# A change to a kernel

A Trainium2 kernel in raw Bass for eight cores. Each change is traced through the code before it is run; then its result is given, and at the end why.

## The inputs

From the reference program:

~~~python
kernel_name = 'mk_recurrent_d2_jaxref_r8_a1a90c'
~~~

The reference program's inputs, by name, type and shape, before any split over the cores:

~~~text
L0_attn_x: float32 [4, 1024, 128]
L0_attn_g1: float32 [128]
L0_attn_b1: float32 [128]
L0_attn_Wqkv_a: float32 [128, 384]
L0_attn_bqkv_a: float32 [384]
L0_attn_Wp_a: float32 [128, 128]
L0_attn_bp_a: float32 [128]
L0_attn_Wqkv_s: float32 [128, 384]
L0_attn_bqkv_s: float32 [384]
L0_attn_Wo_s: float32 [128, 128]
L0_attn_bo_s: float32 [128]
L0_attn_Wo: float32 [128, 128]
L0_attn_bo: float32 [128]
L0_attn_gm: float32 [128]
L0_attn_bm: float32 [128]
L0_attn_W1: float32 [128, 512]
L0_attn_b1m: float32 [512]
L0_attn_W2: float32 [512, 128]
L0_attn_b2m: float32 [128]
L0_ffn_W_fc: float32 [512, 128]
L0_ffn_ln_w: float32 [512]
L0_ffn_ln_b: float32 [512]
L0_ffn_W_proj: float32 [128, 512]
L1_attn_wq: float32 [1024, 128]
L1_attn_wk: float32 [1024, 128]
L1_attn_wv: float32 [1024, 128]
L1_attn_wo: float32 [128, 1024]
L1_ffn_w_gate: float32 [352, 128]
L1_ffn_w_up: float32 [352, 128]
L1_ffn_w_down: float32 [128, 352]
~~~

## The kernel

This version passes the check below. Parts that the changes do not touch are left out, as marked.

~~~python
from contextlib import ExitStack
import numpy as np
import concourse.bass as bass
from concourse import mybir
F32 = mybir.dt.float32
F32R = mybir.dt.float32r
BF16 = mybir.dt.bfloat16
I32 = mybir.dt.int32
ALU = mybir.AluOpType
ACT = mybir.ActivationFunctionType
X = mybir.AxisListType.X
NB, L, C = 1, 1024, 128
NCORES, NSEQ = 8, 4
P = 128
T = L // P
# ... lines 16 to 22 left out
WIN_SCALE = float(np.float32(1) / np.sqrt(np.float32(E0)))
L1_SCALE = float(E1) ** -0.5
NEG = -1e30
LN_EPS = 1e-5
C_ID, C_KLE, C_JGT, C_BLK, C_CAUS, C_SELA, C_SELB, C_HM, C_HMS, C_H4, C_PICK = (
    0, 128, 256, 384, 512, 768, 896, 1024, 1032, 1040, 1044)
C_N = 1046
W_QKVA, W_QKVS, W_PA, W_OS, W_O, W_1, W_2, W_FC, W_PROJ = 0, 384, 768, 896, 1024, 1152, 1664, 2176, 2688
W_N = 3200
V_G1, V_B1, V_BQA, V_BKA, V_BQS, V_BKS, V_BPA, V_BOS, V_GM, V_BM, V_B1M, V_LNW, V_LNB = (
    0, 1, 2, 3, 4, 5, 6, 7, 8, 9, 10, 14, 18)
V_N = 22
R_BV, R_BO, R_B2 = 0, 256, 384
R_N = 512
JOBS = (
    [("xaT", "a", 0), ("ka", "v", 1), ("qa", "v", 2), ("ks", "a", 3)]
    + [(f"KT{t}", "av"[t % 2], t) for t in range(4)]
    + [("qs", "a", 0)]
    + [(f"QT{t}", "av"[t % 2], (t + 1) % 4) for t in range(4)]
    + [("xnT", "v", 1), ("v0", "v", 3), ("v1", "v", 2),
     ("sumT0", "a", "b4"), ("mixed0", "v", "b0"), ("sumT1", "a", "b5")]
    + [("fT_00", "a", "b1"), ("fT_10", "a", "b2"), ("mixed1", "v", "b3"), ("fT_20", "v", "b6"), ("fT_30", "v", "b7")]
    + [(f"fT_{f}1", "aavv"[f], ("b1", "b2", "b6", "b7")[f]) for f in range(FB)]
    + [("ffn0", "a", "b4"), ("hT0", "v", "b0"), ("ffn1", "a", "b5"), ("hT1", "v", "b3")]
    + [(f"w1_{f}0", "a", ("b1", "b2", "b6", "b7")[f]) for f in range(FB)]
    + [(f"w1_{f}1", "a", ("b4", "b5", "b1", "b2")[f]) for f in range(FB)]
    + [("mlp0", "v", "b0"), ("mlp1", "v", "b3"), ("x1T0", "a", "b0"), ("x1T1", "a", "b3")]
)
JOB = {name: k for k, (name, _, _) in enumerate(JOBS)}
def drained_count(k):
    return sum(1 for _, e, _ in JOBS[:k + 1] if e == JOBS[k][1])
def banks_of(k):
    where = JOBS[k][2]
    return (int(where[1]),) if isinstance(where, str) else (2 * where, 2 * where + 1)
def before_on_banks(k):
    last = {max((i for i in range(k) if n in banks_of(i)), default=None) for n in banks_of(k)}
    return sorted(last - {None})
class Signal:
    def __init__(self, sem, per_seq, before=0):
        self.sem, self.per_seq, self.before = sem, per_seq, before
    def __call__(self, b, count):
        return self.sem, b * self.per_seq + (self.before + count)
TQ = T // 2
SLOTS = (3, 2, 1, 0)
WIDTH = [2 * P * (j + 1) for j in range(TQ)]
P_AT = [sum(WIDTH[:j]) for j in range(TQ)]
GROUPS = (((4, 2), (5, 2)), ((6, 3), (2, 1)), ((7, 3), (3, 1)), ((0, 0),), ((1, 0),))
NG = len(GROUPS)
NPT = 3
# ... lines 72 to 78 stand in the diff
def v_tiles_of(i):
    return range(V_AHEAD + 2 * (i - 1), V_AHEAD + 2 * i) if 1 <= i <= (V_ALL - V_AHEAD) // 2 else range(0)
def ring_order():
    uses = [("k", 0, 0), ("k", 0, 1), ("q", 0)]
    for i in range(NPAIR + 2):
        p, r, more = i - 1, i - 2, i + 1 < NPAIR
        pair = 0 <= p < NPAIR
        uses += [("rd", r), ("t", r, 3, 0)] if r >= 0 else []
        uses += [("t", p, 0, 0)] if pair else []
        uses += [("k", i + 1, 1)] if more else []
        uses += [("out", 1)] if r == NPAIR - 1 else []
        uses += [("t", p, 1, 0), ("t", p, 1, 1)] if pair else []
        uses += [("v", m) for m in range(4)] if i == 0 else []
        uses += [("out", 0)] if r == NPAIR // 2 - 1 else []
        uses += [("t", p, 2, 0), ("t", p, 2, 1)] if pair else []
        uses += [("q", i + 1), ("k", i + 1, 0)] if more else []
        uses += [("t", p, 0, 1)] if pair else []
        uses += [("v", m) for m in range(4, V_AHEAD)] if i == 0 else []
        uses += [("t", p, 4, 1), ("t", p, 4, 0), ("t", p, 3, 1)] if pair else []
        uses += [("v", m) for m in v_tiles_of(i)]
        uses += [("x", name) for name in X_AT.get(i, ())]
    return uses
VPAD = 24 + 32 * H0
RING = ring_order()
RING_AT = {use: at for at, use in enumerate(RING)}
RING_BANKS = (4, 5, 7)
T_ORDER = ((0, 1, 2, 4, 3), (1, 2, 0, 4, 3))
HALF = TQ // 2 * FI
WN = 2 * 3 * P + FI
FP4_STEPS = 18
FP4_BEFORE = 4
def program(nc, x, head_w, wv_t, wo_t, wtab, vtab, rtab, ctab, w_gate, w_up, w_down, out):
    with ExitStack() as ctx:
        def sb(name, shape, dt=F32):
            return ctx.enter_context(nc.sbuf_tensor(name, shape, dt))
        def sem(name):
            return ctx.enter_context(nc.semaphore(name))
        def sig(name, per_seq, before=0):
            return Signal(sem(name), per_seq, before)
        cst = sb("cst", [P, C_N])
        vec = sb("vec", [P, V_N])
        row = sb("row", [P, R_N])
        ident = cst[:, C_ID:C_ID + P]
        hmask = cst[:, C_HM:C_HM + HH]
        hmask_s = cst[:, C_HMS:C_HMS + HH]
        gmask = cst[:, C_H4:C_H4 + GH]
        ident_b = sb("ident_b", [P, P], BF16)
        causal_b = sb("causal_b", [P, 2 * P], BF16)
        sel = [cst[:, C_SELA:C_SELA + P], cst[:, C_SELB:C_SELB + P]]
# ... lines 128 to 140 left out
        xn = sb("xn", [P, T, C])
        xa = sb("xa", [P, T, C])
        tmp = sb("tmp", [P, T, C])
# ... lines 144 to 149 left out
        x1 = sb("x1", [P, T, C])
# ... lines 151 to 153 left out
        wnat = xn[:, 0:2 * 3, :].rearrange("p (k t) c -> p k t c", k=2)
        wdn_rest = sb("wdn_rest", [P, FI - 2 * P])
        wstage = ((xn[:, :, :].rearrange("p t c -> p (t c)"), slice(0, T * C)), (wdn_rest[:, :], slice(T * C, WN)))
# ... lines 157 to 177 left out
        rd_wide = tmp[:, TQ:T, :].rearrange("p t (h e) -> p t h e", h=2)
        qsc = sb("qsc", [P, 2, 4 * (WN // QB)])
        sg = x1[:, :, :].rearrange("p t c -> p (t c)")[:, 0:2 * FI].rearrange("p (k n) -> p k n", k=2)
        qfm = [w[:, k * GH:(k + 1) * GH, :] for k in range(2) for w in (x1, s0, gate)]
# ... lines 182 to 207 left out
        if True:
            def sb1(name, shape, dt=F32):
                return ctx.enter_context(nc.sbuf_tensor(name, shape, dt))
            kT_hi, kT_lo = ([sb1(f"kT_{part}{k}", [P, L], F32R) for k in range(2)] for part in ("hi", "lo"))
            qT_hi, qT_lo = ([sb1(f"qT_{part}{k}", [P, TQ * P], F32R) for k in range(2)] for part in ("hi", "lo"))
# ... lines 213 to 215 left out
            fa, fs, fy, fz0, fz1 = (sb1(f"fp4_{k}", [P, WN]) for k in "asyzw")
# ... lines 217 to 229 left out
        rdT, xqT = (hw_flat[:, k * 512:(k + 1) * 512] for k in range(2, 4))
        xnq = xa[:, TQ:T, :]
        xdq = xa[:, 0:TQ, :]
        x1q = s0[:, 0:TQ, :]
# ... lines 234 to 342 left out
        xnq_ready = sem("xnq_ready")
        x1q_ready = sem("x1q_ready")
# ... lines 345 to 392 left out
        def _(sp):
# ... lines 394 to 408 left out
            sp.dma_start(xn[:, 6:8, :].rearrange("p t c -> p (t c)"), w_down[:, 0:2 * P]).then_inc(wstage_in, 16)
# ... lines 410 to 414 left out
        def _(pool):
# ... lines 416 to 424 left out
            def rstd(b, k, dst, src):
                pool.wait_ge(*stat_in(b, k + 1))
                pool.tensor_tensor(dst, src, mhalf[:, :], ALU.pow).then_inc(rstd_out.sem, 1)
# ... lines 428 to 434 left out
            pool.tensor_scalar(wq, wq, WIN_SCALE, 0.0, ALU.mult, ALU.add).then_inc(wq_scaled, 1)
# ... lines 436 to 444 left out
            for b in range(NB):
                pool.wait_ge(row_in, 16)
                drained(pool, b, "xaT")
                pool.tensor_tensor(xa[:, :, :], xn[:, :, :], row[:, R_BO:R_BO + C].unsqueeze(1)
                                   .broadcast_to([P, T, C]), ALU.add).then_inc(xb_ready.sem, 1)
# ... lines 450 to 476 left out
                def state_sum(n):
                    if n == 1:
                        pool.wait_ge(*kv_out(b, 2))
                        pool.tensor_copy(state[:, 1, :], tmp[:, 0, :]).then_inc(state_step.sem, 1)
                    else:
                        pool.wait_ge(*state_step(b, n - 1))
                        pool.tensor_tensor(state[:, n, :], state[:, n - 1, :], tmp[:, n - 1, :], ALU.add)\
                            .then_inc(state_step.sem, 1)
                def lin_values(n):
                    if n < 5:
                        pool.wait_ge(*win_pv(b, T - 1 if n < 2 else T))
                    else:
                        pool.wait_ge(*lin_pv(b, n - 4))
                    pool.tensor_copy(pad_heads(lin_pad[n % 5]), val[:, n, C:2 * C].rearrange("p (h e) -> p h e", e=E0))\
                        .then_inc(lin_padded.sem, 1)
                def lin_mask(n):
                    pool.wait_ge(*lin_raw(b, n + 1))
                    to = am[(4 * n + 3) % 8]
                    pool.tensor_tensor(to, to, cst[:, C_KLE:C_KLE + P].unsqueeze(1).broadcast_to([P, GH, P]), ALU.mult)\
                        .then_inc(lin_own.sem, 1)
                pad_values(0)
                for n in range(T):
                    for u in range(4 * n, 4 * n + 3):
                        win_mask(u)
                    if n + 1 < T:
                        pad_values(n + 1)
                    win_mask(4 * n + 3)
                    if n == 4:
                        pool.wait_ge(*scan_out(b, 4))
                        pool.tensor_tensor(z2[:, :], z0[:, :], qf[:, :], ALU.mult).then_inc(den_in.sem, 1)
                    elif n == 6:
                        pool.wait_ge(*den_rec(b, 1))
                        pool.tensor_copy(lin_rd, z1[:, P:2 * P].rearrange("p (t h) -> p t h", h=H0).unsqueeze(3)
                                         .broadcast_to([P, T, H0, E0])).then_inc(den_wide.sem, 1)
                    if n in (1, 2, 3, 5, 6, 7):
                        mask_queries(n - 1 - (n > 4))
                for n in range(5):
                    lin_values(n)
                state_sum(1)
                for n in range(T):
                    lin_mask(n)
                    if n + 2 < T:
                        state_sum(n + 2)
                    if n < 2:
                        mask_queries(n + 6)
                    if 5 <= n + 4 < T:
                        lin_values(n + 4)
                    if n == 5:
                        rstd(b, 2, hst[:, 4, :], hst[:, 3, :])
                for a in range(2):
                    rstd_half(3 + a, a)
                pick = [cst[:, C_PICK + k:C_PICK + k + 1] for k in range(2)]
                fown = [0]
                def flink(ins):
                    fown[0] += 1
# ... lines 532 to 540 stand in the diff
                    size = (WN, TQ * C, HALF, HALF)[part]
                    nb = WN // QB
                    fa_, fs_, fy_ = fa[:, 0:size], fs[:, 0:size], fy[:, 0:size]
                    b3 = lambda ap: ap.rearrange("p (n q) -> p n q", q=QB)
                    scale = lambda k: qsc[:, k, part * nb:part * nb + size // QB].unsqueeze(2)\
                        .broadcast_to([P, size // QB, QB])
                    if n == 0:
                        pool.wait_ge(fp4_abs, 2 * (part + 1))
                        pool.wait_ge(fp4_scale, part + 1)
                        flink(pool.tensor_tensor(b3(fa_), b3(fa_), scale(1), ALU.mult))
                    elif n == 1:
                        flink(pool.tensor_tensor(b3(fs_), b3(fs_), scale(0), ALU.mult))
                    elif n == 2:
                        flink(pool.tensor_scalar(fy_, fa_, 0.25, None, ALU.is_gt))
                    elif n < FP4_STEPS - 1:
                        op = fp4_chain[n - 3]
                        if op == "double":
                            flink(pool.tensor_tensor(fz0[:, 0:size], fz0[:, 0:size], fz0[:, 0:size], ALU.add))
                        elif op == "add":
                            flink(pool.tensor_tensor(fz0[:, 0:size], fz0[:, 0:size], fz1[:, 0:size], ALU.add))
                        elif op == "sum":
                            flink(pool.tensor_tensor(fy_, fy_, fz0[:, 0:size], ALU.add))
                        elif op == "step":
                            flink(pool.tensor_tensor(fy_, fy_, fz1[:, 0:size], ALU.add))
                        else:
                            flink(pool.tensor_scalar((fz0 if n == 3 else fz1)[:, 0:size], fa_, op, None, ALU.is_gt))
                    else:
                        dst = wdq if part == 0 else (
                            xdq if part == 1 else hh[:, (part - 2) * 2:(part - 1) * 2, :]).rearrange("p t n -> p (t n)")
                        pool.tensor_tensor(dst, fy_, fs_, ALU.mult).then_inc(fp4_done, 1)
                for n in range(FP4_STEPS):
                    if n == FP4_BEFORE:
# ... lines 573 to 583 stand in the diff
        def _(act):
            act.dma_start(vec[:, :], vtab).then_inc(vec_in, 16)
            act.dma_start(cst[:, :], ctab).then_inc(cst_in, 16)
            act.dma_start(wts[:, 0:W_PA], wtab[:, 0:W_PA]).then_inc(qkv_in, 16)
            act.dma_start(row[:, :], rtab.partition_broadcast(P)).then_inc(row_in, 16)
            act.wait_ge(cst_in, 16)
            act.wait_ge(vec_in, 16)
            for dst, src, n in ((ident_b, C_ID, P), (causal_b, C_CAUS, 2 * P)):
                act.activation(dst[:, :], cst[:, src:src + n], ACT.Copy).then_inc(set_a, 1)
            act.wait_ge(wts_in, 16)
            id4 = ident.rearrange("p (g t e) -> p t g e", t=4, e=E0)
            act.wait_ge(zero_reps, 1)
            for k, reps_of in enumerate(((0, 1), (2, 3), (0, 2), (1, 3))):
                to = pick_rep[:, k, :, :].rearrange("p t (g r e) -> p t g r e", r=4, e=E0)
                for rep in reps_of:
                    act.activation(to[:, :, :, rep, :], id4, ACT.Copy).then_inc(reps, 1)
            for k, w in enumerate((W_FC, W_PROJ)):
                act.activation(gate[:, 4 * k:4 * k + 4, :].rearrange("p t c -> p (t c)"), wts[:, w:w + FF], ACT.Abs,
                               accum_out=rsum[:, k:k + 1]).then_inc(abs_sums, 1)
            act.wait_ge(set_v, 5)
            for b in range(NB):
                def full(name):
                    act.wait_ge(*filled(b, JOB[name] + 1))
                full("xaT")
                act.activation(xaT[:, :], jflat("xaT"), ACT.Identity, bias=vec[:, V_B1:V_B1 + 1],
                               scale=vec[:, V_G1:V_G1 + 1]).then_inc(by_a.sem, 1)
                def features(job, neg_part, pos_part, bias, minus_bias, scale):
                    full(job)
                    act.activation(neg_part[:, :], jflat(job), ACT.Relu, bias=minus_bias, scale=-scale)\
                       .then_inc(feat_neg.sem, 1)
                    act.activation(pos_part[:, :], jflat(job), ACT.Relu, bias=bias, scale=scale).then_inc(by_a.sem, 1)
                    act.wait_ge(*feat_neg(b, 1 if job == "ks" else 2))
                    act.activation(neg_part[:, :], neg_part[:, :], ACT.Exp, scale=-1.0).then_inc(feat_exp.sem, 1)
                def split_hi_part(name, hi, bias):
                    full(name)
                    act.activation(hi[:, :], jflat(name), ACT.Identity, bias=bias).then_inc(split_hi.sem, 1)
                def copy_rep(name, dst):
                    full(name)
                    act.activation(dst[:, :], jflat(name), ACT.Copy).then_inc(by_a.sem, 1)
                split_hi_part("ka", ka_hi, vec[:, V_BKA:V_BKA + 1])
                split_hi_part("qa", qa_hi, bqa_s[:, 0:1])
                features("ks", z2, z3, vec[:, V_BKS:V_BKS + 1], bks_neg[:, 0:1], 1.0)
                copy_rep("KT0", KT[0])
                copy_rep("KT2", KT[2])
                features("qs", z0, z1, bqs_s[:, 0:1], bqs_neg[:, 0:1], WIN_SCALE)
                copy_rep("QT0", QT[0])
                copy_rep("QT2", QT[2])
                def win_whole(u):
                    act.wait_ge(*win_tr(b, u + 1))
# ... lines 633 to 709 left out
                def ln_squares(k, src):
                    act.wait_ge(*ln_mean(b, k + 1))
                    for t in range(4 * (k % 2), 4 * (k % 2) + 4):
                        ins = act.activation(tmp[:, t, :], src[:, t, :], ACT.Square, bias=st[:, 1, t:t + 1],
# ... lines 714 to 723 left out
                for dst, func in ((fa, ACT.Abs), (fs, ACT.Sign)):
                    for src, at in wstage:
                        ins = act.activation(dst[:, at], src, func)
# ... lines 727 to 745 left out
                ln_squares(2, x1)
                weights_part(0)
                weights_part(1)
                ln_squares(3, x1)
# ... lines 750 to 754 left out
                act.activation(xqT, bank(6), ACT.Copy).then_inc(xq_ready, 1)
# ... lines 756 to 779 left out
                    if p:
                        act.wait_ge(o_ready, p)
                    act.activation(rdT, ring_bank("rd", p), ACT.Copy).then_inc(rT_ready, 1)
                def fp4_parts(part):
                    act.wait_ge(fp4_done, part)
                    if part == 1:
                        src, size = xnq.rearrange("p t n -> p (t n)"), TQ * C
                        act.wait_ge(xnq_ready, 1)
                    else:
                        src, size = hh[:, (part - 2) * 2:(part - 1) * 2, :].rearrange("p t n -> p (t n)"), HALF
                        act.wait_ge(x_by_v, 2 * (part - 1))
                    act.activation(fa[:, 0:size], src, ACT.Abs).then_inc(fp4_abs, 1)
                    act.activation(fs[:, 0:size], src, ACT.Sign).then_inc(fp4_abs, 1)
                def ffn_part(name):
                    if name[0] == "u":
                        return
                    src = ring_bank("x", name)
                    act.wait_ge(x_full, X_JOBS.index(name) + 1)
                    if name == "xqT":
                        act.activation(xaT[:, 0:TQ * P], src, ACT.Copy).then_inc(x_by_a, 1)
                    elif name[0] == "w":
                        k = int(name[1])
                        n = min(P, FI - k * P)
                        for a in range(2):
                            act.activation(wgT[:, a, k * P:k * P + n], src[:, a * P:a * P + n], ACT.Copy)
                        act.activation(wdT[0:n, k, :], src[0:n, 2 * P:3 * P], ACT.Copy).then_inc(x_by_a, 1)
                    elif name == "down":
                        act.activation(gate[:, 0:TQ, :], src.rearrange("p (t c) -> p t c", t=TQ), ACT.Silu).then_inc(x_by_a, 1)
                    elif name[0] == "g":
                        if name == "g0":
                            act.wait_ge(x1q_ready, 1)
                        act.activation(sg[:, int(name[1]) % 2, :], src[:, 0:FI], ACT.Silu).then_inc(x_by_a, 1)
                    else:
                        k = int(name[3])
                        n = min(P, FI - k * P)
                        act.activation(hqT[k][0:n, :], src[0:n, :], ACT.Copy).then_inc(x_by_a, 1)
                k_hi_part(0, 0)
                k_hi_part(0, 1)
                q_hi_part(0)
                for i in range(NPAIR + 2):
                    p, r, now, more = i - 1, i - 2, i < NPAIR, i + 1 < NPAIR
                    behind = 0 <= p < NPAIR
                    if r >= 0:
                        rdenT_part(r)
                        pt_part(r, 3)
                    if behind:
                        pt_part(p, 0)
                    if more:
                        k_hi_part(i + 1, 1)
# ... lines 829 to 834 stand in the diff
                        v_part(0)
                        v_part(2)
                    if behind:
                        pt_part(p, 2)
                    if now:
                        exp(i, 1, 0)
                        exp(i, 1, 1)
                    if more:
                        q_hi_part(i + 1)
                        k_hi_part(i + 1, 0)
                    if now:
                        exp(i, 2, 0)
                        exp(i, 2, 1)
                        exp(i, 3, 0)
                        exp(i, 3, 1)
                    if i == 0:
                        v_part(4)
                        v_part(6)
                    if behind:
                        pt_part(p, 4)
# ... lines 855 to 865 stand in the diff
        @block.vector
        def _(dve):
            own = [0]
            def bc(ap, n):
                return ap.unsqueeze(2).broadcast_to([P, ap.shape[1], n])
            def bcm(ap, n):
                return ap.unsqueeze(1).broadcast_to([P, n, ap.shape[1]])
            def slink(ins):
                own[0] += 1
                ins.then_inc(v_own, 1)
                dve.wait_ge(v_own, own[0])
            def center_step(link, src, step):
                if step == 0:
                    link(dve.tensor_reduce(st[:, 0, :], src, X, ALU.add))
                    link(dve.tensor_scalar(st[:, 1, :], st[:, 0, :], -1.0 / C, None, ALU.mult))
                if step == 1:
                    link(dve.tensor_tensor(xc[:, :, :], src, bc(st[:, 1, :], C), ALU.add))
                if step == 2:
                    link(dve.tensor_tensor(tmp[:, :, :], xc[:, :, :], xc[:, :, :], ALU.mult))
                if step == 3:
                    link(dve.tensor_reduce(st[:, 6, :], tmp[:, :, :], X, ALU.add))
                if step == 4:
                    dve.tensor_scalar(st[:, 2, :], st[:, 6, :], 1.0 / C, LN_EPS, ALU.mult, ALU.add)\
                       .then_inc(stat_in.sem, 1)
            def center(link, b, k, src):
                for step in range(5):
                    center_step(link, src, step)
                dve.wait_ge(*rstd_out(b, k + 1))
            def fp4_scales(link, part, *srcs):
                at = part * (WN // QB)
                first = at
                for src in srcs:
                    n = src.shape[1] * src.shape[2] // QB
                    link(dve.tensor_reduce(qsc[:, 0, at:at + n], src.rearrange("p t (n q) -> p (t n) q", q=QB), X,
                                           ALU.max, apply_absolute_value=True))
                    at += n
                sc, rs = qsc[:, 0, first:at], qsc[:, 1, first:at]
                link(dve.tensor_scalar(sc, sc, 1.0 / 6.0, 1e-12, ALU.mult, ALU.max))
                link(dve.reciprocal(rs, sc))
                dve.tensor_scalar(sc, sc, 0.5, None, ALU.mult).then_inc(fp4_scale, 1)
            def scale_xn(link, b):
                dve.wait_ge(*rstd_out(b, 1))
                dve.tensor_tensor(xn[:, :, :], xc[:, :, :], bc(st[:, 3, :], C), ALU.mult).then_inc(xn_ready.sem, 1)
                link(dve.tensor_tensor(st[:, 1, :], st[:, 3, :], st[:, 3, :], ALU.mult))
                link(dve.scalar_tensor_tensor(st[:, 7, :], st[:, 6, :], 1.0 / C, st[:, 1, :], ALU.mult, ALU.mult))
                dve.tensor_scalar(st[:, 4, :], st[:, 7, :], LN_EPS, None, ALU.add).then_inc(stat_in.sem, 1)
            def scale_xa(b):
                dve.wait_ge(*rstd_out(b, 2))
                dve.wait_ge(*xn_ready(b, 1))
                dve.tensor_tensor(xa[:, :, :], xn[:, :, :], bc(st[:, 5, :], C), ALU.mult).then_inc(xn_ready.sem, 1)
# ... lines 916 to 925 left out
            dve.tensor_tensor(bsum[:, :], vec[:, V_BPA:V_BPA + 1], vec[:, V_BOS:V_BOS + 1], ALU.add).then_inc(set_v, 1)
            dve.wait_ge(set_pe, 1)
            slink(dve.tensor_scalar(half[:, 0:2], bank(7)[:, 0:2], 1.0 / (FF * C), 1e-6, ALU.mult, ALU.add))
# ... lines 929 to 932 left out
            for b in range(NB):
                own[0] = 0
                def link(ins):
# ... lines 936 to 940 left out
                def split_lo_part(k, name, lo, hi, bias):
                    dve.wait_ge(*split_hi(b, k))
                    dve.scalar_tensor_tensor(lo[:, :], jflat(name), bias, hi[:, :], ALU.add, ALU.subtract)\
                       .then_inc(by_v.sem, 1)
                def copy_rep(name, dst):
                    full(name)
                    dve.tensor_copy(dst[:, :], jflat(name)).then_inc(by_v.sem, 1)
                def feature(k, pos_part, ee, ff):
                    dve.wait_ge(*feat_exp(b, k))
                    dve.scalar_tensor_tensor(ff[:, :], ee[:, :], 0.0001, pos_part[:, :], ALU.add, ALU.add)\
# ... lines 951 to 962 left out
                for k in range(2):
                    full(f"v{k}")
                    dve.tensor_tensor(val[:, 4 * k:4 * k + 4, :],
                                      jflat(f"v{k}").rearrange("p (t n) -> p t n", n=2 * C),
                                      bcm(row[:, R_BV:R_BV + 2 * C], 4), ALU.add).then_inc(by_v.sem, 1)
# ... lines 968 to 980 left out
                def win_norm(n):
                    dve.wait_ge(*win_pv(b, n + 1))
                    link(dve.reciprocal(rden_w[:, :], bank(7)[:, P:2 * P]))
                    dve.tensor_tensor(winT[:, n * P:(n + 1) * P], bank(7)[:, 0:P], rden_w[:, :], ALU.mult)\
                       .then_inc(win_out.sem, 1)
                def kv_evac(k):
                    dve.wait_ge(*kv_full(b, k + 1))
                    m = 4 - k
                    dve.tensor_tensor(tmp[:, 4 * k:4 * k + m, :], bank(6)[:, 0:m * P].rearrange("p (t c) -> p t c", t=m),
# ... lines 990 to 1005 left out
                for n in range(T + 1):
# ... lines 1007 to 1013 left out
                    if n < 4:
# ... lines 1015 to 1017 left out
                        dve.tensor_tensor_scan(z0[:, at], kf[:, at], kf[:, at], z0[:, at.start - 1:at.start] if n else 0.0,
                                               ALU.add, ALU.bypass).then_inc(scan_out.sem, 1)
                    if n in (3, 4):
                        kv_evac(n - 3)
                    if n == 5:
                        dve.wait_ge(*den_full(b, 1))
                        dve.tensor_scalar(z1[:, 0:P], bank(6)[:, 0:P], 1e-6, None, ALU.add).then_inc(den_out.sem, 1)
# ... lines 1025 to 1032 left out
                for n in range(T + 1):
# ... lines 1034 to 1038 left out
                    if n == 2:
                        dve.wait_ge(wstage_in, 16 * 6)
                        fp4_scales(link, 0, xn[:, :, :], wdn_rest[:, :].unsqueeze(1))
# ... lines 1042 to 1046 left out
                    if n == 5:
                        dve.wait_ge(*hid_sq(b, 1))
                        dve.tensor_scalar(hst[:, 3, :], hst[:, 2, :], 1.0 / FF, LN_EPS, ALU.mult, ALU.add)\
# ... lines 1050 to 1055 left out
                def ln_mean_part(src, a):
                    at = half_of(a)
                    link(dve.tensor_reduce(st[:, 0, at], src[:, at, :], X, ALU.add))
                    dve.tensor_scalar(st[:, 1, at], st[:, 0, at], -1.0 / C, None, ALU.mult).then_inc(ln_mean.sem, 1)
                def ln_var_part(k, a):
                    at = half_of(a)
                    dve.wait_ge(*ln_sq(b, k + 1))
                    dve.tensor_scalar(st[:, 2, at], st[:, 6, at], 1.0 / C, LN_EPS, ALU.mult, ALU.add)\
                       .then_inc(stat_in.sem, 1)
                def ln_norm_part(k, dst, src, a):
                    dve.wait_ge(*rstd_out(b, 4 + k))
                    for t in range(4 * a, 4 * a + 4):
                        ins = dve.tensor_scalar(dst[:, t, :], src[:, t, :], st[:, 1, t:t + 1], st[:, 3, t:t + 1],
                                                ALU.add, ALU.mult)
                    ins.then_inc(xn_ready.sem, 1)
                def mixed_part(a):
                    at = half_of(a)
                    full(f"mixed{a}")
                    dve.tensor_tensor(s0[:, at, :], jtiles(f"mixed{a}"), xa[:, at, :], ALU.add).then_inc(by_v.sem, 1)
                    drained(dve, b, f"mixed{a}")
                    ln_mean_part(s0, a)
                def gated_part(a):
                    at = half_of(a)
                    drained(dve, b, f"ffn{a}")
                    link(dve.tensor_tensor(tmp[:, at, :], s0[:, at, :], gate[:, at, :], ALU.mult))
                    link(dve.tensor_tensor(s0[:, at, :], tmp[:, at, :], xs[:, at, :], ALU.add))
                def mlp_part(a):
                    at = half_of(a)
                    full(f"mlp{a}")
                    dve.tensor_tensor(tmp[:, at, :], jtiles(f"mlp{a}"), gate[:, at, :], ALU.mult).then_inc(by_v.sem, 1)
                    drained(dve, b, f"mlp{a}")
                    link(dve.tensor_tensor(x1[:, at, :], tmp[:, at, :], s0[:, at, :], ALU.add))
                    ln_mean_part(x1, a)
                for t in range(4, T):
                    dve.tensor_scalar(hid[:, t, :], hid[:, t, :], hst[:, 1, t:t + 1], hst[:, 4, t:t + 1],
                                      ALU.add, ALU.mult).then_inc(hid_norm_v.sem, 1)
                dve.wait_ge(*xb_ready(b, 1))
                def scaled_part(name, dst, scale, bias):
                    full(name)
                    dve.tensor_scalar(dst, jflat(name), vec[:, scale:scale + 1], vec[:, bias:bias + 1], ALU.mult, ALU.add)\
                       .then_inc(by_v.sem, 1)
                def feature_part(f, a):
                    scaled_part(f"fT_{f}{a}", hidT[:, f, a * 512:(a + 1) * 512], V_LNW + f, V_LNB + f)
                def normed_part(a):
                    scaled_part(f"hT{a}", xaT[:, a * 512:(a + 1) * 512], V_GM, V_BM)
                mixed_part(0)
                mixed_part(1)
                feature_part(2, 0)
                ln_var_part(0, 0)
                feature_part(3, 0)
                ln_norm_part(0, xa, s0, 0)
                feature_part(2, 1)
                ln_var_part(1, 1)
                feature_part(3, 1)
                normed_part(0)
                ln_norm_part(1, xa, s0, 1)
                normed_part(1)
                dve.wait_ge(*xn_ready(b, 4))
                link(dve.tensor_tensor(s0[:, :, :], s0[:, :, :], bcm(row[:, R_B2:R_B2 + C], T), ALU.add))
                gated_part(0)
                gated_part(1)
                dve.wait_ge(fp4_abs, 2)
                mlp_part(0)
                ln_var_part(2, 0)
                mlp_part(1)
                ln_norm_part(2, xn, x1, 0)
                ln_var_part(3, 1)
                ln_norm_part(3, xn, x1, 1)
                def k_lo_part(i, a):
                    dve.wait_ge(k_hi, k_count(i, a))
                    at = slice(a * 512, (a + 1) * 512)
                    dve.tensor_tensor(kT_lo[i % 2][:, at], ring_bank("k", i, a), kT_hi[i % 2][:, at], ALU.subtract)\
                       .then_inc(k_lo, 1)
                def q_lo_part(i):
                    dve.wait_ge(q_hi, i + 1)
                    dve.scalar_tensor_tensor(qT_lo[i % 2][:, :], ring_bank("q", i), L1_SCALE, qT_hi[i % 2][:, :],
                                             ALU.mult, ALU.subtract).then_inc(q_lo, 1)
                def row_max(i, n, h):
                    j = SLOTS[n]
                    dve.wait_ge(s_full, (i * TQ + n) * 2 + h + 1)
# ... lines 1136 to 1143 stand in the diff
                def pt_part(p, g):
                    n = p * NG + g
                    dve.wait_ge(t_full[1], t_count(p, g, 1))
                    if n >= NPT:
                        dve.wait_ge(pv_done, n - NPT + 1)
                    dve.tensor_copy(pt[n % NPT][1], ring_bank("t", p, g, 1)).then_inc(t_b, 1)
                def out_part(p):
                    dve.wait_ge(rT_ready, p + 1)
                    dve.wait_ge(pv_done, (p + 1) * NG)
                    if p == NPAIR // 2:
                        dve.wait_ge(out_half, 1)
                    dve.tensor_tensor(oT[p % 4], bank(6), rdT, ALU.mult).then_inc(o_ready, 1)
                def v_part(m):
                    dve.wait_ge(v_full, m + 1)
                    dve.tensor_copy(vall[m // T][:, m % T, :, :].rearrange("p h e -> p (h e)"), ring_bank("v", m))\
                       .then_inc(v_by_v, 1)
                def ffn_part(name):
                    if name[0] == "u":
                        t = int(name[1])
                        dve.wait_ge(x_full, X_JOBS.index(name) + 1)
                        dve.wait_ge(x_by_a, X_BY_A.index(f"g{t}") + 1)
                        dve.tensor_tensor(hh[:, t, :], ring_bank("x", name)[:, 0:FI], sg[:, t % 2, :], ALU.mult)\
                           .then_inc(x_by_v, 1)
                k_lo_part(0, 0)
                k_lo_part(0, 1)
                q_lo_part(0)
                for i in range(NPAIR + 2):
                    p, r, now, more = i - 1, i - 2, i < NPAIR, i + 1 < NPAIR
                    behind = 0 <= p < NPAIR
                    if now:
                        row_max(i, 0, 0)
                        row_max(i, 0, 1)
                    if more:
                        k_lo_part(i + 1, 1)
                    if r >= 0:
                        out_part(r)
                    if behind:
                        pt_part(p, 1)
                    if i == 0:
                        v_part(1)
                        v_part(3)
                    if r == NPAIR // 2 - 1:
                        dve.wait_ge(out_full, 1)
                        dve.tensor_copy(acc, ring_bank("out", 0).rearrange("p (t c) -> p t c", t=TQ)).then_inc(out_half, 1)
                    if now:
                        row_max(i, 1, 0)
                        row_max(i, 1, 1)
                    if behind:
                        pt_part(p, 2)
                        pt_part(p, 0)
                    if more:
                        q_lo_part(i + 1)
                    if now:
                        row_max(i, 2, 0)
                        row_max(i, 2, 1)
                    if more:
                        k_lo_part(i + 1, 0)
                    if now:
                        row_max(i, 3, 0)
                        row_max(i, 3, 1)
# ... lines 1204 to 1211 stand in the diff
                        row_rden(p)
                    for m in v_tiles_of(i):
                        if m % 2:
# ... lines 1215 to 1221 stand in the diff
                dve.wait_ge(x_by_a, len(X_BY_A))
                dve.wait_ge(out_half, 1)
                dve.wait_ge(x1q_ready, 1)
                link(dve.tensor_tensor(tmp[:, 0:TQ, :], acc, gate[:, 0:TQ, :], ALU.mult))
                link(dve.tensor_tensor(resid, tmp[:, 0:TQ, :], x1q, ALU.add))
                dve.wait_ge(out_full, 2)
                last = ring_bank("out", 1).rearrange("p (t c) -> p t c", t=TQ)
                link(dve.tensor_tensor(tmp[:, 0:TQ, :], last, gate[:, 0:TQ, :], ALU.mult))
                dve.tensor_tensor(xdq, tmp[:, 0:TQ, :], resid, ALU.add).then_inc(ready, 1)
        @block.tensor
        def _(pe):
            def mm(o, lhsT, rhs, start=True, stop=True, **kw):
                return pe.matmul(o, lhsT, rhs, start=start, stop=stop, **kw)
            pe.wait_ge(cst_in, 16)
            pe.wait_ge(pool_const, 7)
            pe.wait_ge(abs_sums, 2)
            mm(bank(7)[:, 0:2], ones[:, :], rsum[:, :]).then_inc(set_pe, 1)
            for b in range(NB):
                def begin(name):
                    for k in before_on_banks(JOB[name]):
                        drained(pe, b, JOBS[k][0])
                def end(ins):
                    ins.then_inc(filled.sem, 1)
                def transpose_tiles(name, src):
                    begin(name)
                    for t in range(T):
                        ins = pe.transpose(jtiles(name)[:, t, :], src[:, t, :], ident)
                    end(ins)
                def wide(name, lhsT, rhs):
                    begin(name)
                    for a in range(2):
                        ins = mm(jflat(name)[:, a * 512:(a + 1) * 512], lhsT, rhs[:, a * 512:(a + 1) * 512])
                    end(ins)
                pe.wait_ge(*xn_ready(b, 2))
                transpose_tiles("xaT", xa)
                drained(pe, b, "xaT")
                pe.wait_ge(qkv_in, 16)
                def replicate(name, t, k, hi, lo):
                    begin(name)
                    for a in range(2):
                        at = slice(a * 512, (a + 1) * 512)
                        mm(jflat(name)[:, at], pick_rep[:, k, t, :], hi[:, at], stop=False)
                        ins = mm(jflat(name)[:, at], pick_rep[:, k + 1, t, :], lo[:, at], start=False)
                    end(ins)
                wide("ka", wts[:, W_QKVA + C:W_QKVA + 2 * C], xaT)
                pe.wait_ge(wq_scaled, 1)
                wide("qa", wts[:, W_QKVA:W_QKVA + C], xaT)
                pe.wait_ge(set_v, 8)
                wide("ks", wts[:, W_QKVS + C:W_QKVS + 2 * C], xaT)
# ... lines 1271 to 1278 left out
                transpose_tiles("xnT", xn)
# ... lines 1280 to 1319 left out
                def win_sum(n, at, values, probs_of, first, last):
                    for j in range(GH):
                        for g in range(4):
                            ins = mm(bank(7)[32 * g:32 * g + 32, at:at + P], values(GH * g + j),
                                     probs_of[(4 * n + 2 * (g // 2) + j // 2) % 6][:, 2 * (g % 2) + j % 2, :],
                                     start=first and j == 0,
# ... lines 1326 to 1481 left out
                def transpose_half(name, a, src, normed):
                    begin(f"{name}{a}")
                    pe.wait_ge(*xn_ready(b, normed))
                    for t in range(4 * a, 4 * a + 4):
                        ins = pe.transpose(jtiles(f"{name}{a}")[:, t % 4, :], src[:, t, :], ident)
# ... lines 1487 to 1533 left out
                def proj_q(i):
                    mm(take("q", i), wqkT[:, 0, i, :], xqT).then_inc(q_full, 1)
# ... lines 1536 to 1609 left out
                def ffn(name):
# ... lines 1611 to 1618 left out
                    elif name == "xqT":
# ... lines 1620 to 1629 left out
                    elif name[0] in "gu":
                        t = int(name[1])
                        if name == "g0":
                            pe.wait_ge(x_by_a, X_BY_A.index("xqT") + 1)
# ... lines 1634 to 1641 left out
                def select_queries(*slots):
                    for j in slots:
                        for k in range(2):
                            ins = mm(bank(6)[:, j * P:(j + 1) * P], xn[:, 2 * j + k, :], sel[k], start=(k == 0), stop=(k == 1))
# ... lines 1646 to 1652 left out
                transpose_half("x1T", 0, xn, 5)
# ... lines 1654 to 1656 left out
                transpose_half("x1T", 1, xn, 6)
# ... lines 1658 to 1662 left out
                for i in range(NPAIR + 2):
# ... lines 1664 to 1716 left out
                    for name in X_AT.get(i, ()):
                        ffn(name)
                project_out(1, 7)
def kernel(**inputs):
# ... lines 1721 to 1738 left out
    def ctab(half):
        first, second = one * (half == 0), one * (half == 1)
        tri, full = (f > p) * np.float32(NEG), np.full((P, P), np.float32(NEG))
        return np.concatenate([
            (p == f) * one, (p <= f) * one, (f > p) * one, (p // E0 == f // E0) * one,
            tri if half == 0 else tri * 0, full if half == 0 else tri,
            (p == f) * first, (p == f) * second,
            (p % 64 // E0 == f[:, 0:HH]) * one, (p % 64 // E0 == f[:, 0:HH]) * np.float32(WIN_SCALE),
            (p % 32 // E0 == f[:, 0:GH]) * one, np.full((P, 1), first), np.full((P, 1), second)],
# ... lines 1748 to 1762 left out
~~~

## The check

Each version is built for the chip and then run in the instruction-level simulator with its race detector on. The run must end, and the outputs must be finite and agree with the reference within bounds. A version can fail by a data race, a semaphore race, a deadlock, NaN or inf, wrong values, a read of memory that it has not written, or a refusal by the build. The simulator fills memory that was never written with NaN and refuses most reads of bytes that still belong to an earlier tile.

## Change 1, to the kernel above

~~~diff
--- before.py
+++ after.py
@@ -72,7 +72,7 @@
 NPAIR = H1 // 2
 PW = 2 * E1
 V_ALL, V_AHEAD = 2 * T, T
-X_AT = {1: ("w0", "w1", "w2"), 2: ("xqT",), 3: ("g0", "u0", "g1", "u1", "g2", "u2", "g3", "u3"),
+X_AT = {2: ("w0", "w1", "w2"), 3: ("xqT",), 4: ("g0", "u0", "g1", "u1", "g2", "u2", "g3", "u3"),
         7: ("hqT0", "hqT1", "hqT2"), 8: ("down",)}
 X_JOBS = [name for names in X_AT.values() for name in names]
 X_BY_A = [name for name in X_JOBS if name[0] != "u"]
@@ -532,9 +532,10 @@
                     ins.then_inc(f_own, 1)
                     pool.wait_ge(f_own, fown[0])
                 def own_blocks(dst, src):
-                    flink(pool.tensor_scalar(tmp[:, 0:TQ, :], src[:, 0::2, :], pick[0], None, ALU.mult))
-                    flink(pool.tensor_scalar(tmp[:, TQ:T, :], src[:, 1::2, :], pick[1], None, ALU.mult))
-                    return pool.tensor_tensor(dst, tmp[:, 0:TQ, :], tmp[:, TQ:T, :], ALU.add)
+                    first, second = (z[:, 0:TQ * C].rearrange("p (t c) -> p t c", t=TQ) for z in (fz0, fz1))
+                    flink(pool.tensor_scalar(first, src[:, 0::2, :], pick[0], None, ALU.mult))
+                    flink(pool.tensor_scalar(second, src[:, 1::2, :], pick[1], None, ALU.mult))
+                    return pool.tensor_tensor(dst, first, second, ALU.add)
                 fp4_chain = (5.0, "double", 3.5, "add", 2.5, "add", "double", "sum",
                              0.75, "step", 1.25, "step", 1.75, "step")
                 def fp4_step(part, n):
@@ -573,11 +574,12 @@
                         for a in range(2):
                             rstd_half(5 + a, a)
                         pool.wait_ge(*xn_ready(b, 6))
-                        own_blocks(xnq, xn).then_inc(xnq_ready, 1)
-                        pool.wait_ge(xnq_ready, 1)
                     fp4_step(0, n)
-                own_blocks(x1q, x1).then_inc(x1q_ready, 1)
+                own_blocks(xnq, xn).then_inc(xnq_ready, 1)
+                pool.wait_ge(xnq_ready, 1)
                 for part in range(1, 4):
+                    if part == 2:
+                        own_blocks(x1q, x1).then_inc(x1q_ready, 1)
                     for n in range(FP4_STEPS):
                         fp4_step(part, n)
         @block.scalar
@@ -829,6 +831,8 @@
                     if now:
                         exp(i, 0, 0)
                         exp(i, 0, 1)
+                    if i == 2:
+                        fp4_parts(1)
                     if behind:
                         pt_part(p, 1)
                     if i == 0:
@@ -855,11 +859,9 @@
                     for m in v_tiles_of(i):
                         if m % 2 == 0:
                             v_part(m)
-                    if i == 1:
-                        fp4_parts(1)
                     for name in X_AT.get(i, ()):
                         ffn_part(name)
-                    if i == 3:
+                    if i == 4:
                         fp4_parts(2)
                     if i == 5:
                         fp4_parts(3)
@@ -1136,8 +1138,6 @@
                     dve.tensor_reduce(nm1[:, i % 2, h, j:j + 1], scores_of(j, h), X, ALU.max, negate=True).then_inc(s_max, 1)
                 def row_rden(p):
                     dve.wait_ge(s_exp, (p + 1) * 2 * TQ)
-                    if p == 0:
-                        dve.wait_ge(x1q_ready, 1)
                     link(dve.reciprocal(rd1[:, :, :], dn1[:, p % 2, :, :]))
                     dve.tensor_copy(rd_wide, rd1[:, :, :].rearrange("p h j -> p j h").unsqueeze(3)
                                     .broadcast_to([P, TQ, 2, E1])).then_inc(r_ready, 1)
@@ -1204,8 +1204,6 @@
                     if i == 0:
                         v_part(5)
                         v_part(7)
-                        dve.wait_ge(xnq_ready, 1)
-                        fp4_scales(link, 1, xnq)
                     if behind:
                         pt_part(p, 4)
                         pt_part(p, 3)
@@ -1215,7 +1213,10 @@
                             v_part(m)
                     for name in X_AT.get(i, ()):
                         ffn_part(name)
-                    if i == 3:
+                    if i == 1:
+                        dve.wait_ge(xnq_ready, 1)
+                        fp4_scales(link, 1, xnq)
+                    if i == 4:
                         for k in range(2):
                             dve.wait_ge(x_by_v, 2 * (k + 1))
                             fp4_scales(link, 2 + k, hh[:, 2 * k:2 * k + 2, :])
~~~

### Trace

1. The diff, hunk by hunk.
 - `X_AT`: w0–w2 move from i=1 to 2, xqT from 2 to 3, g/u from 3 to 4. hqT (7) and down (8) stay.
 - `own_blocks`: scratch moves from `tmp[:, 0:TQ]` and `tmp[:, TQ:T]` to the first 512 columns of `fz0` and `fz1`.
 - Pool main: `xnq` is built after all 18 steps of part 0 instead of inside step 4. `x1q` is built between parts 1 and 2 instead of before part 1.
 - ACT: `fp4_parts(1)` goes from the end of i=1 to the middle of i=2, and `fp4_parts(2)` from i=3 to i=4.
 - DVE: `row_rden` loses its `x1q_ready` wait. `fp4_scales(link, 1, xnq)` moves from i=0 to the end of i=1, and the scales of parts 2 and 3 from i=3 to i=4.

2. `X_AT` and the names derived from it. `X_JOBS` flattens the dict in insertion order: w0, w1, w2, xqT, g0, u0 and so on. That order is unchanged, so every `X_JOBS.index(...)+1` and `X_BY_A.index(...)+1` keeps its value. `RING` is built from the same dict, with the x uses last in iteration i. PE, ACT and DVE all run `for name in X_AT.get(i, ())` at the end of iteration i, after the v tiles. For i=4 all follow the order t, v14, v15, then g0, u0, and so on. The body of `take` is left out; its positions come from one list.

3. Does `sg` still have its WAR order? ACT writes `sg[:, 0, :]` for g0 and again for g2, with no `x_by_v` wait of its own. In ring order g0, u0, g1, u1, g2, job g2 lies three places after u0, so it has u0's bank among three. Refilling that bank needs u0 drained, which is the DVE read of `sg` slot 0. The relative positions of these jobs did not change, though the wait inside `take` is not printed.

4. New scratch sizes. `fz0` is [P, WN] with WN = 768+FI. `TQ*C` is 4*128 = 512, so the slice fits and splits into [P, 4, 128], matching `src[:, 0::2, :]`. Both are fp32 SBUF operands on Pool, which is legal, and `pick[k]` is still a [P,1] scalar.

5. Is `fz0` or `fz1` live when `own_blocks` writes it? For `xnq`, part 0 has ended. Its last fz accesses are the "sum" read of `fz0` (n=10) and the "step" read of `fz1` (n=16), each inside `flink`, which waits for completion. Step 17 reads only `fy_` and `fs_`. Had `own_blocks` stayed at n==4, it would have destroyed the `fz0` mask written at n=3; the move avoids that.

6. After the `xnq` sum, `pool.wait_ge(xnq_ready, 1)` holds Pool until the reads of `fz0`/`fz1` complete, so part 1 may overwrite them. For `x1q` no such wait follows. Can part 2, n=3, write `fz0` before the `x1q` sum has read it? The Trainium skill's GPSIMD page warns that consecutive Pool instructions are no barrier between cores, so program order alone is not used here. Part 2, n=0 waits `fp4_abs` ≥ 6. That needs ACT's `fp4_parts(2)`, which sits at the end of i=4, after ACT's g0, and g0 has `act.wait_ge(x1q_ready, 1)`. So the sixth increment follows completion of the `x1q` sum, and the write is ordered.

7. The removed wait in `row_rden`. It protected `rd_wide = tmp[:, TQ:T]` from Pool's scratch. Pool no longer touches `tmp` in `own_blocks`. Other late users of `tmp` are the ACT squares, which DVE waited for by `ln_sq` in `ln_var_part(3, 1)`, and DVE's own `mlp_part`, linked. Nothing of Pool's remains there. The closing `tmp[:, 0:TQ]` write is likewise free of it.

8. Did that wait also order something else on DVE? Later writers to `x1` and `s0` matter. `sg` lies in `x1`, and its first ACT write waits `x1q_ready`. DVE's u0 waits for g0's `x_by_a`, so everything on DVE from i=4's u0 onward is after `x1q`. The final `resid` read of `x1q` has its own wait. Placement of `oT`, `acc` and `pt` is in left-out lines. `acc` is written at r = NPAIR//2−1, and `oT[0]` at i=2 after the `xnq_ready` wait but not after `x1q`; no printed line puts either on `x1` or on `s0[:, 0:TQ]`.

9. Sources of the moved reads. `xn` is complete by `pool.wait_ge(*xn_ready(b, 6))` at n==4, still before both calls. `x1` was written before the normalisation that raised that count. Could `wdq`, now written before `xn` is read, overlie `xn`? Part 0 writes WN columns, with WN = 1024 + (FI−256), while `xn` has 1024 and `wdn_rest` carries a positive remainder. A flat WN range therefore does not fit `xn`; its declaration is left out.

10. Deadlock check, first trips.
 - Pool part 0 needs `fp4_abs` 2 and `fp4_scale` 1, both raised before the attention loop, plus the rstd inputs from DVE, also before it. It then raises `fp4_done` 1 and `xnq_ready`.
 - DVE at i=1 waits `xnq_ready`, which is met, and raises `fp4_scale` to 2.
 - ACT at i=2 waits `fp4_done` 1 and `xnq_ready`, then raises `fp4_abs` to 4.
 - Part 1 waits for 4 and 2, finishes with `fp4_done` 2, and Pool builds `x1q` without waiting for any other engine.
 - PE's xqT at i=3 needs `xdq`; its exact wait is left out.

11. Middle trip, i=4. ACT's g0 needs xqT drained (i=3) and `x1q_ready`, both reachable. DVE raises `x_by_v` to 4 with u0–u3. ACT's `fp4_parts(2)` needs `x_by_v` 2 and `fp4_done` 2. DVE scales raise `fp4_scale` to 3 and 4. At i=5 `fp4_parts(3)` needs `fp4_done` 3, which Pool's part 2 gives with `fp4_abs` 6 and scale 3. Part 3 gives `fp4_done` 4, with hqT only at i=7. No cycle appears.

12. Buffers of `fp4_parts(1)`. It overwrites `fa` and `fs` after `fp4_done` ≥ 1, so part 0's last read of `fs` is complete. `own_blocks` touches neither. `fp4_scales(link, 1, xnq)` writes the columns of `qsc` starting at WN//QB, disjoint from part 0's. `fp4_scale` still rises in order 1, 2, 3, 4 from one engine, and each wait is a cumulative count.

13. Weighing. No count disagrees, no scratch is overwritten while live, and no wait cycle exists. The riskiest new access is part 2's write of `fz0` after the unwaited `x1q` sum; it closes through `act.wait_ge(x1q_ready, 1)` in g0 ahead of `fp4_parts(2)`. The remaining risk is a hidden alias on `x1` or `s0` that leaned on the removed DVE wait. The forecast is a pass.

Verdict before the run: it passes the check (chance of passing: 86 in 100).

### Result

The version passed the check. It also gave the right result on a Trainium2 chip.

## Why change 1 passed

A near version deadlocked:

~~~text
DeadlockException: Deadlock detected!
simulate(): machine quiescent with 24 timeline(s) still parked — deadlock:
  core 0 I-1007: parked on SemWait { wait: SyncWait { sync_type: semaphore, id: 176, ant_name: Some("rden_transposed"), wait_mode: sem_ge_imm, wait_value: Some(1), wait_reg: None }, receive_overhead_ns: 8 }
  core 0 I-1823: parked on SemWait { wait: SyncWait { sync_type: semaphore, id: 199, ant_name: Some("x1q_ready"), wait_mode: sem_ge_imm, wait_value: Some(1), wait_reg: None }, receive_overhead_ns: 7 }
[cut]
~~~

From that version to this one:

~~~diff
--- before.py
+++ after.py
@@ -533,7 +533,8 @@
                     pool.wait_ge(f_own, fown[0])
                 def own_blocks(dst, src):
-                    flink(pool.tensor_scalar(tmp[:, 0:TQ, :], src[:, 0::2, :], pick[0], None, ALU.mult))
-                    flink(pool.tensor_scalar(tmp[:, TQ:T, :], src[:, 1::2, :], pick[1], None, ALU.mult))
-                    return pool.tensor_tensor(dst, tmp[:, 0:TQ, :], tmp[:, TQ:T, :], ALU.add)
+                    first, second = (z[:, 0:TQ * C].rearrange("p (t c) -> p t c", t=TQ) for z in (fz0, fz1))
+                    flink(pool.tensor_scalar(first, src[:, 0::2, :], pick[0], None, ALU.mult))
+                    flink(pool.tensor_scalar(second, src[:, 1::2, :], pick[1], None, ALU.mult))
+                    return pool.tensor_tensor(dst, first, second, ALU.add)
                 fp4_chain = (5.0, "double", 3.5, "add", 2.5, "add", "double", "sum",
                              0.75, "step", 1.25, "step", 1.75, "step")
@@ -1138,6 +1139,4 @@
                 def row_rden(p):
                     dve.wait_ge(s_exp, (p + 1) * 2 * TQ)
-                    if p == 0:
-                        dve.wait_ge(x1q_ready, 1)
                     link(dve.reciprocal(rd1[:, :, :], dn1[:, p % 2, :, :]))
                     dve.tensor_copy(rd_wide, rd1[:, :, :].rearrange("p h j -> p j h").unsqueeze(3)
~~~

The easiest place to break was the tie between DVE's first `row_rden` and Pool's `x1q`. Pool now builds `x1q` only after part 1. `fp4_step(1, 0)` waits `fp4_scale` 2, which DVE raises in `fp4_scales(link, 1, xnq)` at the end of i=1, after `row_rden(0)` in the same queue. It also waits `fp4_abs` 4, which ACT raises in `fp4_parts(1)` at i=2, after `rdenT_part(0)`.

The near version kept `dve.wait_ge(x1q_ready, 1)` in `row_rden`. DVE then waited for `x1q`, Pool for DVE's scale: a cycle of two engines. ACT's path closes a second one through `r_ready`, if PE's transpose of `rd_wide` waits for it; that wait is in left-out lines. The message shows waits parked on `x1q_ready` 1 and `rden_transposed` 1. By the code the first is DVE in `row_rden(0)`: ACT's g0 and DVE's closing wait, the other waiters on `x1q_ready`, come later in their queues. The second is likely ACT at the head of `rdenT_part(0)`, waiting for PE's transpose; it is not DVE's `out_part(0)`, which stands behind `row_rden(0)`. Engines are not printed, the declaration of `rden_transposed` is left out, and the list is cut.

That wait guarded `rd_wide`, which is `tmp[:, TQ:T]`, against `own_blocks` scratch in `tmp`. In the kernel before the change it was satisfiable, because `x1q` preceded part 1. Putting the scratch in `fz0` and `fz1` removes the overlap, so the wait can go. Dropping the wait while keeping `tmp` was not run; by the code it would leave the two unordered. The rule, from the code: a wait must not stand ahead of an increment that its own signal needs.

The trace in hindsight. Steps 7 and 10 decided it: Pool no longer uses `tmp` in `own_blocks`, and the first-trip waits can all be met. The trace never said that the removed wait had to go: step 7 treats it only as a guard of `tmp`, and step 10 omits that `row_rden(0)` precedes the part 1 scales and that `rdenT_part(0)` precedes `fp4_parts(1)`. Steps 3, 8, 9 and 10 rest in part on left-out lines (`take`, `oT`, `acc` and `wdq` placement, PE's xqT wait). The pass settles for this checker the doubts about hidden aliases of `x1`, `s0` and `xn`.

To carry over. When a producer is moved later in one engine's queue, list every wait on its signal and check that none stands ahead of an increment the producer now needs. If such a wait only guarded shared scratch, confirm that the scratch has moved before accepting its removal.
